# A change to a kernel

A Trainium2 kernel in raw Bass. Each change is traced through the code before it is run; then its result is given, and at the end why.

## The inputs

The reference program's inputs, by name, type and shape:

~~~text
x: float32 [4, 512, 128]
ctx_1024: float32 [4, 154, 128]
mask_BxS2_ff1: float32 [4, 154]
mask_Bx1xSxS2_ff0: float32 [4, 1, 512, 154]
L0_xattn_wq: float32 [128, 128]
L0_xattn_wk: float32 [128, 128]
L0_xattn_wv: float32 [128, 128]
L0_xattn_wo: float32 [128, 128]
L0_xattn_bo: float32 [128]
L0_xattn_ln_gamma: float32 [128]
L0_xattn_ln_beta: float32 [128]
L1_xattn_sa_wq: float32 [128, 128]
L1_xattn_sa_bq: float32 [128]
L1_xattn_sa_wk: float32 [128, 128]
L1_xattn_sa_bk: float32 [128]
L1_xattn_sa_wv: float32 [128, 128]
L1_xattn_sa_bv: float32 [128]
L1_xattn_sa_wo: float32 [128, 128]
L1_xattn_sa_bo: float32 [128]
L1_xattn_ca_wq: float32 [128, 128]
L1_xattn_ca_bq: float32 [128]
L1_xattn_ca_wk: float32 [128, 128]
L1_xattn_ca_bk: float32 [128]
L1_xattn_ca_wv: float32 [128, 128]
L1_xattn_ca_bv: float32 [128]
L1_xattn_ca_wo: float32 [128, 128]
L1_xattn_ca_bo: float32 [128]
L1_xattn_ln1_g: float32 [128]
L1_xattn_ln1_b: float32 [128]
L1_xattn_ln2_g: float32 [128]
L1_xattn_ln2_b: float32 [128]
L1_xattn_ln3_g: float32 [128]
L1_xattn_ln3_b: float32 [128]
L1_xattn_router_w: float32 [128, 8]
L1_xattn_router_b: float32 [8]
L1_xattn_e_w1: float32 [8, 128, 512]
L1_xattn_e_b1: float32 [8, 512]
L1_xattn_e_w2: float32 [8, 512, 128]
L1_xattn_e_b2: float32 [8, 128]
L2_xattn_ln1_g: float32 [128]
L2_xattn_ln1_b: float32 [128]
L2_xattn_ln2_g: float32 [128]
L2_xattn_ln2_b: float32 [128]
L2_xattn_ln3_g: float32 [128]
L2_xattn_ln3_b: float32 [128]
L2_xattn_a1_wq: float32 [128, 128]
L2_xattn_a1_wk: float32 [128, 128]
L2_xattn_a1_wv: float32 [128, 128]
L2_xattn_a1_wo: float32 [128, 128]
L2_xattn_a1_bo: float32 [128]
L2_xattn_a2_wq: float32 [128, 128]
L2_xattn_a2_wk: float32 [128, 128]
L2_xattn_a2_wv: float32 [128, 128]
L2_xattn_a2_wo: float32 [128, 128]
L2_xattn_a2_bo: float32 [128]
L2_xattn_ff_w1: float32 [128, 1024]
L2_xattn_ff_b1: float32 [1024]
L2_xattn_ff_w2: float32 [512, 128]
L2_xattn_ff_b2: float32 [128]
L2_xattn_d_q1: float32 [1]
L2_xattn_d_k1: float32 [1]
L2_xattn_d_v1: float32 [1]
L2_xattn_d_w1: float32 [1]
L2_xattn_d_q2: float32 [1]
L2_xattn_d_k2: float32 [1]
L2_xattn_d_v2: float32 [1]
L2_xattn_d_w2: float32 [1]
L3_xattn_ln1_w: float32 [128]
L3_xattn_ln2_w: float32 [128]
L3_xattn_Wq: float32 [128, 1024]
L3_xattn_Wk: float32 [128, 256]
L3_xattn_Wv: float32 [128, 256]
L3_xattn_Wo: float32 [1024, 128]
L3_xattn_Wgate: float32 [128, 512]
L3_xattn_Wup: float32 [128, 512]
L3_xattn_Wdown: float32 [512, 128]
~~~

## The kernel

This version passes the check below. Parts that the changes do not touch are left out, as marked.

~~~python
import concourse.bass as bass
import numpy as np
from concourse import mybir
from contextlib import ExitStack
B, TOKENS, CTX, D = 4, 512, 154, 128
P = 128
HEADS, HD = 16, 8
TILES = TOKENS // P
CTX_TAIL = CTX - P
GQ_HEADS, KV_HEADS, GQ_HD = 16, 4, 64
EXPERTS, FF = 8, 512
CH = FF // P
# ... lines 13 to 15 left out
GROUPS = HEADS // 4
# ... lines 17 to 26 left out
ROWS = ["L1_xattn_sa_bv", "L1_xattn_ca_bv",
# ... lines 28 to 37 left out
STAGES = 9
L0, SELF, CROSS, MOE, QSELF, QCROSS, FF0, GQA, FF1 = range(STAGES)
EXACT_UNITS, QUANT_UNITS = range(0, 12), range(16, 24)
def stage(u):
    return u // B
# ... lines 43 to 45 left out
    return stage(u) in (L0, CROSS, QCROSS)
# ... lines 47 to 60 left out
STEP_BASE, BLOCKS, BATCHES, BATCH_BASE, FIRST_SLOT = {}, [], [], {}, {}
# ... lines 62 to 72 left out
PER = {u: (5 if is_cross(u) else 10) for u in EXACT_UNITS}
# ... lines 74 to 89 left out
QUANT_BASE, QUANT_STEPS = {}, []
# ... lines 91 to 95 left out
def quant_step(n):
    u, n = QUANT_STEPS[n]
    return (u, n // 4, n % 2, 2 * (n // 2 % 2), 2) if is_cross(u) else (u, n // 8, n % 2, n // 2 % 4, 1)
def at(table, slot, *items):
    table.setdefault(slot, []).extend(items)
def schedule():
    exact, moe, quant, ff0, gqa, ff1 = {}, {}, {}, {}, {}, {}
    before = [("ctx", 0), ("x", 0), ("pads", 0), ("K", 0), ("Q", 0), ("kt", 0)]
    for u in EXACT_UNITS:
        f, per, nxt = FIRST_SLOT[u], PER[u], u + 1
# ... lines 106 to 143 left out
    for k in range(B):
        u, f = 12 + k, 16 * k
        if k:
            items = [(0, "M4a", u - 1), (2, "M4b", u - 1), (3, "M5a", u - 1), (5, "M5b", u - 1), (6, "H", u - 1)]
        else:
            items = [(0, "B", 12), (0, "N1", 11), (1, "N2", 11), (2, "W", 11), (4, "M", 11), (5, "H", 11)]
        if k == 1:
            items += [(7, "zv", u)]
        if k + 1 < B:
            items += [(7, "R1", u + 1), (8, "R2", u + 1), (10, "R3", u + 1), (11, "C", u + 1), (13, "B", u + 1)]
        else:
            items += [(8, "Q", u + 1), (10, "K", u + 1), (12, "V", u + 1)]
        for slot, *item in items:
            at(moe, f + slot, tuple(item))
    for u in QUANT_UNITS:
        f, per = QUANT_BASE[u], QUANT_BASE[u + 1] - QUANT_BASE[u]
        if u == 16:
            for slot, name in ((0, "M4a"), (2, "M4b"), (4, "M5a"), (6, "M5b"), (8, "H")):
                at(quant, f + slot, (name, u - 1))
        else:
            for slot, name in zip((5, 6, 8) if per == 16 else (6, 8, 10), "WMH"):
                at(quant, f + slot, (name, u - 1))
        if u + 1 in QUANT_UNITS:
            for slot, name in zip((9, 11, 12) if per == 16 else (14, 18, 22), "QKV"):
# ... lines 168 to 190 stand in the diff
        at(ff1, 4 * k + 2, ("D", 31 + k))
    return [{0: before}, exact, moe, quant, ff0, gqa, ff1, {0: [("D", 35)]}]
# ... lines 193 to 199 stand in the diff
        for slot in sorted(table):
            for item in table[slot]:
                misc[item] = m
                m += THROUGH_MISC.get(item[0], 0)
# ... lines 204 to 208 left out
def out_of(*item):
    return MISC[item] + THROUGH_MISC[item[0]]
def norm_index(u, second=False):
    return u if u < 12 else 12 + 2 * (u - 12) + second if u < 16 else u + 4
HT_SCALE = ["L0_xattn_ln_gamma", "L1_xattn_ln1_g", "L1_xattn_ln2_g", "L2_xattn_ln1_g",
# ... lines 214 to 217 left out
POST_BIAS = ["L0_xattn_ln_beta", "L1_xattn_ln1_b", "L1_xattn_ln2_b", "L1_xattn_ln3_b"]
NEXT_BIAS = ["L1_xattn_sa_bo", "L1_xattn_ca_bo", None, "L2_xattn_a1_bo", "L2_xattn_a2_bo", "L2_xattn_ff_b2"]
def build(nc, io, out):
# ... lines 221 to 223 left out
    with ctx:
# ... lines 225 to 240 left out
        exp_scale = sb("exp_scale", [P, 2])
# ... lines 242 to 252 left out
        hT = sb("hT", [P, B, TOKENS])
# ... lines 254 to 267 left out
        top_score = sb("top_score", [P, TILES * HEADS])
        minus_top = sb("minus_top", [P, TILES * HEADS])
# ... lines 270 to 285 left out
        def place(area, at):
# ... lines 287 to 306 left out
        gq_wq, gq_wq_rot = put([P, GQ_HEADS * GQ_HD]), put([P, GQ_HEADS * GQ_HD])
        gq_wk, gq_wk_rot = put([P, KV_HEADS, 2 * GQ_HD]), put([P, KV_HEADS, 2 * GQ_HD])
        gq_wv, gq_wo = put([P, KV_HEADS * GQ_HD]), put([P, GQ_HEADS // 2, D])
# ... lines 310 to 343 left out
        gq_oT = put([P, GQ_HEADS // 2, TOKENS])
# ... lines 345 to 355 left out
        misc = ctx.enter_context(nc.psum_tensor("misc", [P, 512], fp32))
        misc_t = misc[:, :].rearrange("p (t d) -> p t d", t=TILES)
# ... lines 358 to 372 left out
        misc_raised = sem("misc_raised")
        misc_read = sem("misc_read")
# ... lines 375 to 413 left out
        quant_top = sem("quant_top")
        quant_top_scaled = sem("quant_top_scaled")
# ... lines 416 to 454 left out
        with nc.Block() as once:
# ... lines 456 to 505 left out
            def _(dve):
# ... lines 507 to 530 left out
                for n in range(2):
                    of, to = ROWS.index(NEXT_BIAS[n]), ROWS.index(POST_BIAS[n])
                    nc.vector.tensor_tensor(rows[:, to, :], rows[:, to, :], rows[:, of, :], ALU.add)
        with nc.Block() as block:
            @block.sync
            def _(sp):
# ... lines 537 to 577 left out
                for b in range(B):
                    sp.wait_ge(ff_added, B + b + 1)
                    sp.dma_start(out_dram[slice(b, b + 1), :, :, :].rearrange("a p t d -> p (a t) d"),
                                 y[:, (FF1 * B + b) % 2, :, :]).then_inc(out_written[b], 16)
# ... lines 582 to 584 left out
            def _(pe):
                def to_misc(m):
                    if m:
                        pe.wait_ge(misc_read, m)
# ... lines 589 to 595 left out
                def wait_features(u):
                    pe.wait_ge(misc_read, out_of("x", u) if stage(u) == L0 else out_of("H", u - B))
                def item(name, u, n=None):
# ... lines 599 to 612 left out
                    elif name == "K":
                        if is_cross(u):
                            pe.wait_ge(misc_read, out_of("ctx", b))
# ... lines 616 to 625 left out
                    elif name == "V":
                        if is_cross(u):
                            pe.wait_ge(misc_read, out_of("ctx", b))
                            tiles, kv = [(0, P), (1, CTX_TAIL)], ctxT[:, b, :]
                        else:
                            wait_features(u)
                            tiles, kv = [(k, P) for k in range(TILES)], hT[:, b, :]
                        for k, rows_k in tiles:
                            ins = nc.tensor.matmul(misc[0:rows_k, k * D:(k + 1) * D], kv[:, k * P:k * P + rows_k],
                                                   w_of(u, 2), start=True, stop=True)
                        ins.then_inc(misc_raised, 1)
                    elif name == "tops":
                        pe.wait_ge(top_split, GROUPS * u + n + 1)
# ... lines 639 to 642 left out
                        ins.then_inc(misc_raised, 1)
                    elif name in ("N1", "N2"):
                        pe.wait_ge(acc_copied, 2 * u + 2)
                        for half in range(2):
# ... lines 647 to 658 stand in the diff
                            pe.wait_ge(misc_read, out_of("N2", u))
                        else:
                            pe.wait_ge(oT_ready, u - 15)
                        for t in range(TILES):
                            ins = nc.tensor.matmul(misc_t[:, t, :], oT[:, t * P:(t + 1) * P], w_of(u, 3),
                                                   start=True, stop=True)
                        ins.then_inc(misc_raised, 1)
                    elif name == "H":
# ... lines 667 to 669 left out
                    elif name == "cnc":
                        pe.wait_ge(ctx_normed, b + 1)
                        raise_context(ctx_n).then_inc(misc_raised, 1)
                    elif name == "R1":
                        wait_features(u)
                        for t in range(TILES):
                            ins = nc.tensor.matmul(misc[:, t * EXPERTS:(t + 1) * EXPERTS], hT[:, b, t * P:(t + 1) * P],
# ... lines 677 to 684 left out
                    elif name == "B":
                        pe.wait_ge(misc_read, out_of("C", u))
                        pe.wait_ge(ff_in, 48)
                        for t in range(TILES):
                            ins = nc.tensor.matmul(misc_t[:, t, :], combineT[:, t * P:(t + 1) * P], e_b2[:, :],
                                                   start=True, stop=True)
                        ins.then_inc(misc_raised, 1)
                    elif name == "gK":
                        pe.wait_ge(misc_read, out_of("cnc", 4 + b))
# ... lines 694 to 697 left out
                    elif name == "gV":
# ... lines 699 to 702 left out
                    elif name == "gt":
                        pe.wait_ge(gq_p_ready, TILES * (GROUPS * b + n + 1))
                        for t in range(TILES):
                            ins = nc.tensor.transpose(misc[:, t * P:(t + 1) * P],
# ... lines 707 to 720 stand in the diff
                    if i == 0:
                        pe.wait_ge(k_stacked, 32 * len(K_TERMS) * (u + 1))
                        pe.wait_ge(q_stacked, 32 * len(Q_TERMS) * (u + 1))
                        if stage(u) == L0:
# ... lines 725 to 746 left out
                def scores_transposed(w):
# ... lines 748 to 750 left out
                    if w == 0 or BLOCKS[w - 1][1] != g:
                        pe.wait_ge(misc_read, out_of("tops", u, g))
# ... lines 753 to 773 left out
                def weigh_batch(n):
# ... lines 775 to 777 left out
                    if b == 0:
                        pe.wait_ge(misc_read, out_of("V", u))
# ... lines 780 to 785 left out
                    for i, ((j, k, q0, c0), src) in enumerate(sorted(pieces, key=lambda z: z[0][1])):
                        src = src[:, c0:c0 + TOKENS - q0]
                        if j is None:
                            of = g % 2 * P
# ... lines 790 to 809 left out
                def up(n):
# ... lines 811 to 814 left out
                    if e == 0:
                        pe.wait_ge(misc_read, out_of("H", 8 + b))
# ... lines 817 to 843 left out
                def scores_quant(i):
                    u, t, a, h, heads = quant_step(i)
# ... lines 846 to 858 left out
                def raise_codes(i):
                    u, t, a, h, heads = quant_step(i)
# ... lines 861 to 863 left out
                    for k in range(TILES):
                        first = k % 2 * CTX + k // 2 * P if is_cross(u) else k * P
                        for j in range(2):
                            of = slice((2 * k + j) * P, (2 * k + j + 1) * P)
# ... lines 868 to 870 left out
                def weigh_pair(n):
                    u, t, _, first, heads = quant_step(2 * n)
# ... lines 873 to 899 left out
                def feed_forward(first, items, w_g, w_u, w_d):
# ... lines 901 to 911 left out
                    for s in range(B * CH):
                        n, k, c = first + s, s // CH, s % CH
                        if c == 0:
                            pe.wait_ge(misc_read, out_of("H", (20 if first == 0 else 28) + k))
# ... lines 916 to 927 left out
                pe.wait_ge(codes_copied, len(QUANT_STEPS))
                pe.wait_ge(quant_exp, len(QUANT_STEPS))
                feed_forward(0, FF0_ITEMS, ff_w1[:, FF:], ff_w1[:, 0:FF], ff_w2)
                def scores_grouped(i):
                    b, g, t = i // GROUPED, i % GROUPED // TILES, i % TILES
                    if t == 0:
                        pe.wait_ge(gq_q_ready, GQ_HEADS // 2 * b + 2 * g + 2)
                        pe.wait_ge(gq_k_ready, KV_HEADS * b + g + 1)
# ... lines 936 to 951 left out
                def weigh_grouped(g, z):
                    n, b = 2 * g + z, g // GROUPS
                    of = slice(g % GROUPS * GQ_HD, (g % GROUPS + 1) * GQ_HD)
                    pe.wait_ge(gq_copied["dve"], 2 * g + 2)
                    pe.wait_ge(gq_copied["act"], 2 * g + 2)
                    pe.wait_ge(misc_read, out_of("gt", 28 + b, g % GROUPS))
                    pe.wait_ge(misc_read, out_of("gV", 28 + b))
                    if n:
                        pe.wait_ge(gq_oT_ready, n)
                    for odd in range(2):
                        nc.tensor.matmul(acc[GQ_HD * odd:GQ_HD * (odd + 1), :], gq_v[:, b % 2, 0, of],
                                         gq_pT[:, g % 2, 2 * z + odd, :], start=True, stop=False)
                    for odd in range(2):
                        r = slice(32 * (2 * z + odd), 32 * (2 * z + odd) + 32)
                        ins = nc.tensor.matmul(acc[GQ_HD * odd:GQ_HD * (odd + 1), :], gq_v[r, b % 2, 1, of],
                                               gq_pT_tail[r, g % 2, :], start=False, stop=True)
                    ins.then_inc(gq_weighed, 1)
                pe.wait_ge(gate_ready, B * CH)
                pe.wait_ge(ff_h_ready, B * CH)
# ... lines 971 to 986 stand in the diff
                pe.wait_ge(gq_copied["dve"], GROUPED * B // 2)
                feed_forward(B * CH, FF1_ITEMS, w_gate, w_up, w_down)
            @block.scalar
            def _(act):
# ... lines 991 to 993 left out
                def item(name, u, n=None):
# ... lines 995 to 1000 left out
                    elif name == "x":
                        act.wait_ge(misc_raised, m + 1)
                        nc.scalar.copy(hT[:, b, :], misc[:, :]).then_inc(misc_read, 1)
                    elif name == "K" and u in EXACT_UNITS:
# ... lines 1005 to 1012 left out
                        if is_cross(u):
                            act.wait_ge(misc_read, out_of("ctx", b))
# ... lines 1015 to 1030 left out
                    elif name == "H":
                        act.wait_ge(misc_raised, m + 1)
                        scale = col(HT_SCALE[stage(u)])
# ... lines 1034 to 1052 left out
                    elif name == "gV":
                        if b:
                            act.wait_ge(misc_raised, out_of("gV", u - 1))
                        tail_four(ctx_nT[:, b, P:CTX], 2 * B + b + 1)
                        act.wait_ge(misc_raised, m + 1)
                        if b >= 2:
                            act.wait_ge(gq_weighed, 2 * GROUPS * (b - 1))
                        nc.scalar.copy(gq_v[:, b % 2, :, :].rearrange("p a d -> p (a d)"), misc[:, :])\
                            .then_inc(misc_read, 1)
                def copy_acc(u, half):
                    act.wait_ge(weighed, BATCH_BASE[u] + (2 if is_cross(u) else 6) * (half + 1))
                    if half == 0 and u:
                        act.wait_ge(misc_raised, out_of("N2", u - 1))
# ... lines 1066 to 1069 left out
                for w, (u, g, _, pieces) in enumerate(BLOCKS):
# ... lines 1071 to 1084 left out
                    for it in EXACT_ITEMS.get(w, ()):
                        item(*it)
# ... lines 1087 to 1096 left out
                for s in range(2 * EXPERTS * B):
                    n, half = s // 2, s % 2
                    if n + 1 < EXPERTS * B:
                        expert((n + 1) * CH + 2 * half)
# ... lines 1101 to 1112 stand in the diff
                            of = slice(z * width, (z + 1) * width)
                            ins = nc.scalar.activation(probs[:, i % 2, j, of], score[i % 2][:, j, of], ACT.Exp,
                                                       bias=minus_top[:, at_col:at_col + 1],
                                                       scale=exp_scale[:, stage(u) - QSELF:stage(u) - QSELF + 1],
                                                       accum_out=total[:, at_col:at_col + 1])
                    ins.then_inc(quant_exp, 1)
                    for it in QUANT_ITEMS.get(i, ()):
                        item(*it)
                def gates(first, items, func):
                    for s in range(B * CH):
                        n, c = first + s, s % CH
# ... lines 1124 to 1126 left out
                        bias = ffb_cols[:, CH + c:CH + c + 1] if first == 0 else 0.0
# ... lines 1128 to 1139 left out
                for i in range(GROUPED * B + 8):
                    if i < GROUPED * B:
# ... lines 1142 to 1145 left out
                        for h in range(4):
                            at_col = t * HEADS + 4 * g + h
                            ins = nc.scalar.activation(gq_exp_p[:, i % 3, h, :], shifted[:, i % 3, h, :],
                                                       ACT.Exp, bias=minus_top[:, at_col:at_col + 1],
# ... lines 1150 to 1153 left out
                        copy_probs(v)
                    for z in range(2):
                        n = i - 6 - z
                        if n >= 0 and n % TILES == 0 and n < GROUPED * B:
# ... lines 1158 to 1167 stand in the diff
                order = [0]
                def then(ins):
                    order[0] += 1
                    ins.then_inc(dve_order, 1)
                    dve.wait_ge(dve_order, order[0])
                def statistics(u, src, second=False):
                    for t in range(TILES):
                        ins = nc.vector.bn_stats(stats[:, t, :], src[:, t, :])
                    then(ins)
                    for t in range(TILES):
                        ins = nc.vector.bn_aggr(moments[:, t, :], stats[:, t, :])
                    then(ins)
                    if stage(u) in (FF0, GQA):
                        then(nc.vector.tensor_tensor(spread[:, :], moments[:, :, 0], moments[:, :, 0], ALU.mult))
                        then(nc.vector.tensor_tensor(spread[:, :], spread[:, :], moments[:, :, 1], ALU.add))
                        ins = nc.vector.tensor_scalar(spread[:, :], spread[:, :], 1e-6, None, ALU.add)
                    else:
                        ins = nc.vector.tensor_scalar(spread[:, :], moments[:, :, 1], 1e-5, None, ALU.add)
                    ins.then_inc(stats_ready, 1)
                def normalise(u, src, second=False):
                    n = norm_index(u, second)
                    dve.wait_ge(rstd_ready, n + 1)
                    if u:
                        if not second:
                            dve.wait_ge(misc_raised, out_of("H", u - 1))
# ... lines 1193 to 1207 left out
                def spread_values(u, dst, src, i, j=None):
                    r = slice(src.start_partition(), src.start_partition() + src.shape[0])
                    def heads(z):
# ... lines 1211 to 1219 left out
                def item(name, u, n=None):
# ... lines 1221 to 1224 left out
                    if name == "K" and u in EXACT_UNITS:
                        width = CTX if is_cross(u) else TOKENS
                        if stage(u) == L0:
# ... lines 1228 to 1231 left out
                            nc.vector.tensor_tensor(parts["k"][:, 0, 0:width], misc[:, 0:width], pad_rep[:, b, :],
                                                    ALU.mult).then_inc(misc_read, 1)
# ... lines 1234 to 1255 left out
                    elif name == "N2":
                        dve.wait_ge(misc_raised, m + 1)
                        dve.wait_ge(misc_read, out_of("N1", u))
                        nc.vector.tensor_tensor(oT[:, :], misc[:, :], inv_sum, ALU.mult).then_inc(misc_read, 1)
                    elif name == "W":
# ... lines 1261 to 1266 left out
                        nc.vector.tensor_tensor(dst, misc_t, x[:, b, :, :], ALU.add).then_inc(misc_read, 1)
# ... lines 1268 to 1304 left out
                    elif name == "cnb":
                        dve.wait_ge(ctx_rstd_ready, b + 1)
                        if b:
                            dve.wait_ge(misc_raised, out_of("cnc", u - 1))
# ... lines 1309 to 1336 left out
                    elif name == "R3":
# ... lines 1338 to 1347 left out
                        nc.vector.tensor_tensor(combine[:, u % 2, :, :], combine[:, u % 2, :, :], combine2[:, :, :],
                                                ALU.add).then_inc(combine_ready, 1)
                    elif name == "B":
                        dve.wait_ge(misc_raised, m + 1)
                        dve.wait_ge(x_ready, norm_index(u - B) + 1)
                        nc.vector.tensor_tensor(y[:, u % 2, :, :], misc_t, x[:, b, :, :], ALU.add).then_inc(misc_read, 1)
                    elif name == "Q" and u in QUANT_UNITS:
                        dve.wait_ge(misc_raised, m + 1)
                        nc.vector.tensor_scalar(q_round, misc[:, :], inv_sizes[:, size:size + 1], ROUND,
                                                ALU.mult, ALU.add).then_inc(misc_read, 1)
                        dve.wait_ge(misc_read, m + 1)
                        then(nc.vector.tensor_scalar(q_round, q_round, ROUND - 128.0, ROUND + 127.0, ALU.max, ALU.min))
                        nc.vector.tensor_scalar(qT_codes[:, u % 2, :], q_round, -ROUND, None, ALU.add).then_inc(q_coded, 1)
                    elif name == "K" and u in QUANT_UNITS:
                        width = CTX if is_cross(u) else TOKENS
                        dve.wait_ge(misc_raised, m + 1)
                        nc.vector.tensor_scalar(k_round[:, 0:width], misc[:, 0:width], inv_sizes[:, size + 1:size + 2], ROUND,
                                                ALU.mult, ALU.add).then_inc(misc_read, 1)
# ... lines 1366 to 1372 left out
                    elif name == "V" and u in QUANT_UNITS:
# ... lines 1374 to 1381 left out
                        for k, rows_k in tiles:
                            then(nc.vector.tensor_scalar(v_round[0:rows_k, k, :], v_round[0:rows_k, k, :], ROUND - 128.0,
                                                         ROUND + 127.0, ALU.max, ALU.min))
                            for i in range(4):
                                if is_cross(u):
                                    to = v_quant_tail[0:rows_k, u % 2, :, :] if k else v_quant[:, u % 2, 0, :, :]
                                    to = to.rearrange("p (j i) c -> p j i c", i=4)
                                    of = v_round[0:rows_k, k, :].rearrange("p (j i d) -> p j i d", i=4, d=HD)
                                else:
                                    to = v_quant[:, u % 2, :, :, :].rearrange("p t (j i) c -> p (t j) i c", i=4)
                                    of = v_round.rearrange("p t (j i d) -> p (t j) i d", i=4, d=HD)
                                ins = nc.vector.tensor_scalar(to[:, :, i, HD * i:HD * (i + 1)], of[:, :, i, :], -ROUND, None,
                                                              ALU.add)
                        ins.then_inc(v_coded, 1)
                    elif name == "gK":
# ... lines 1397 to 1399 left out
                        nc.vector.scalar_tensor_tensor(out=k_turn[:, 0, :], in0=misc[:, 0:CTX], scalar=up, in1=cs,
                                                       op0=ALU.mult, op1=ALU.mult)
                        nc.vector.scalar_tensor_tensor(out=k_turn[:, 1, :], in0=misc[:, CTX:2 * CTX], scalar=up, in1=sn,
                                                       op0=ALU.mult, op1=ALU.mult).then_inc(misc_read, 1)
                        dve.wait_ge(misc_read, m + 1)
                        nc.vector.tensor_tensor(gq_kT[:, b % 2, n, :], k_turn[:, 0, :], k_turn[:, 1, :], ALU.add)\
                            .then_inc(gq_k_ready, 1)
                        dve.wait_ge(gq_k_ready, KV_HEADS * b + n + 1)
                    elif name == "gt":
                        dve.wait_ge(misc_raised, m + 1)
# ... lines 1410 to 1424 stand in the diff
                    dve.wait_ge(scores_ready, at_step + 1)
                    tops = minus_top[:, :].rearrange("p (t h) -> p h t", h=HEADS)[:, 2 * c:2 * c + 2, :]
                    if is_cross(u):
# ... lines 1428 to 1432 left out
                def split_tops(u, g):
                    tops = minus_top[:, :].rearrange("p (t h) -> p t h", h=HEADS)[:, :, 4 * g:4 * g + 4]
                    to = top_cols[:, g % 2, :, :, :]
                    dve.wait_ge(top_ready, STEP_BASE[u] + PER_GROUP[u] * (g + 1))
                    if GROUPS * u + g >= 2:
                        two_before = GROUPS * u + g - 2
                        dve.wait_ge(misc_raised, out_of("tops", two_before // GROUPS, two_before % GROUPS))
# ... lines 1440 to 1455 left out
                for s in range(2 * EXPERTS * B):
                    n, half = s // 2, s % 2
                    u, e = 12 + n // EXPERTS, n % EXPERTS
                    if half:
                        dve.wait_ge(down_raised, n + 1)
                        dve.wait_ge(misc_read, out_of("B", u))
# ... lines 1462 to 1470 left out
                def of_step(z, i):
                    u, t, a, h, heads = quant_step(i)
                    z = z[:, :].rearrange("p (t x j i) -> p t x j i", x=2, j=2, i=4)[:, t, a, :, h:h + heads]
                    return z if heads > 1 else z.rearrange("p j i -> p (j i)")
                def copy_codes(i):
# ... lines 1476 to 1478 left out
                    nc.vector.tensor_scalar(pT_codes[:, i % CODE_SLOTS, :, :].rearrange("p k q -> p (k q)"),
                                            trans[i % 2][:, :].bitcast(fp16)[:, 0:2 * P * TILES],
                                            -HALF_ROUND, 255.0, ALU.add, ALU.min).then_inc(codes_copied, 1)
                quant_steps = len(QUANT_STEPS)
                for i in range(quant_steps + QUANT_LAG + 2):
                    if i < quant_steps:
# ... lines 1485 to 1488 left out
                        nc.vector.tensor_reduce(of_step(top_score, i), src, axis=AX.X, op=ALU.max,
                                                negate=True).then_inc(quant_top, 1)
# ... lines 1491 to 1498 left out
                    if i in QUANT_LAST:
                        u = QUANT_LAST[i]
                        dve.wait_ge(pair_weighed, QUANT_BASE[u + 1] // 2)
                        of = stage(u) - QSELF
# ... lines 1503 to 1533 left out
                for i in range(GROUPED * B + 8):
                    if i < GROUPED * B:
# ... lines 1536 to 1542 left out
                        for h in range(4):
                            z, odd = h // 2, h % 2
                            ins = nc.vector.tensor_tensor_reduce(
                                out=shifted[:, i % 3, h, :], in0=score[i % 2][:, odd, z * CTX:(z + 1) * CTX],
                                in1=mask_add[:, b % 2, t, :], scale=1.0, scalar=-3.0e38, op0=ALU.add, op1=ALU.max,
                                accum_out=top_score[:, at_col + h:at_col + h + 1])
# ... lines 1549 to 1554 stand in the diff
                        dve.wait_ge(gq_exp, i)
                        nc.vector.reciprocal(inv_total[:, at_col:at_col + 4], total[:, at_col:at_col + 4]).then_inc(gq_inv, 1)
# ... lines 1557 to 1564 stand in the diff
            def _(pool):
                order = [0]
                def then(ins):
                    order[0] += 1
# ... lines 1569 to 1573 left out
                def based(u, name):
                    return nc.gpsimd.tensor_tensor(x[:, seq(u), :, :], x[:, seq(u), :, :], row_all(name), ALU.add)
                def item(name, u, n=None):
                    b = seq(u)
                    if name == "x":
                        pool.wait_ge(misc_raised, out_of("x", u))
# ... lines 1580 to 1598 left out
                    elif name == "kt":
                        pool.wait_ge(k_stacked, 32 * len(K_TERMS) * (u + 1))
                        two = k_half_ctx[:, u % 2, :, :, :].rearrange("p s (g z) k -> p g z s k", z=2)
                        for s in range(2):
                            r = slice(s * STACK, (s + 1) * STACK)
                            for z in range(2):
                                of = z * P + 64 * z + 32 * s
                                ins = nc.gpsimd.tensor_copy(k_tail[r, u % 2, :, of:of + CTX_TAIL], two[r, :, z, s, P:CTX])
                                if not (s and z):
                                    then(ins)
                        ins.then_inc(k_tail_ready, 1)
                        pool.wait_ge(k_tail_ready, b + 1 + (B if stage(u) == CROSS else 0))
                    elif name == "zk":
# ... lines 1612 to 1618 stand in the diff
                    elif name in ("M", "M4b") and u < 16:
                        k = norm_index(u)
                        pool.wait_ge(normed_ready, TILES * (k + 1))
                        then(nc.gpsimd.tensor_tensor(x[:, b, :, :], normed[:, :, :], row_all(POST_NORMS[stage(u)]), ALU.mult))
                        based(u, POST_BIAS[stage(u)]).then_inc(x_ready, 1)
                        pool.wait_ge(x_ready, k + 1)
                    elif name in ("M", "M5b") and u < 24:
# ... lines 1626 to 1633 left out
                    elif name == "zv":
                        pool.wait_ge(misc_raised, out_of("W", 11))
                        nc.gpsimd.memset(v_quant.rearrange("p a t h c -> p (a t h c)").bitcast(fp32), 0.0)
                        nc.gpsimd.memset(v_quant_tail.rearrange("p a h c -> p (a h c)").bitcast(fp32), 0.0)\
                            .then_inc(v_quant_cleared, 1)
                        pool.wait_ge(v_quant_cleared, 1)
                    elif name == "zg":
# ... lines 1641 to 1648 stand in the diff
                    for slot in sorted(table):
                        for it in table[slot]:
                            item(*it)
                def of_step(z, i):
                    u, t, a, h, heads = quant_step(i)
                    z = z[:, :].rearrange("p (t x j i) -> p t x j i", x=2, j=2, i=4)[:, t, a, :, h:h + heads]
# ... lines 1655 to 1665 stand in the diff
                        pool.wait_ge(quant_inv, i)
                        if not is_cross(u):
                            then(nc.gpsimd.tensor_scalar(of_step(inv_total, i - 1), of_step(inv_total, i - 1),
                                                         inv_sizes[:, 3:4], None, ALU.mult))
                        if i >= 3:
                            pool.wait_ge(codes_raised, i - 2)
                        for j in range(2):
                            for z in range(heads):
                                at_col = t * HEADS + 4 * (2 * a + j) + h + z
                                of = slice(z * width, (z + 1) * width)
                                ins = nc.gpsimd.tensor_scalar(codes[:, (i - 1) % 2, j, of], probs[:, (i - 1) % 2, j, of],
                                                              inv_total[:, at_col:at_col + 1], HALF_ROUND, ALU.mult, ALU.add)
                        ins.then_inc(codes_ready, 1)
                    for it in QUANT_ITEMS.get(i, ()):
                        item(*it)
                for slot in sorted(FF0_ITEMS):
                    for it in FF0_ITEMS[slot]:
                        item(*it)
                for i in range(GROUPED * B + 8):
                    if 1 <= i < GROUPED * B + 1:
# ... lines 1686 to 1690 left out
                        if t == 0 and v >= 2 * TILES:
                            before = v // TILES - 2
                            pool.wait_ge(misc_raised, out_of("gt", 28 + before // GROUPS, before % GROUPS))
                        at_col = t * HEADS + 4 * g
                        inv = inv_total[:, at_col:at_col + 4].unsqueeze(2)
                        nc.gpsimd.tensor_tensor(gq_p[:, v % 2, :, :], gq_exp_p[:, v % 3, :, 0:P],
# ... lines 1697 to 1704 stand in the diff
def constants():
    c = {}
    c["ident"] = np.eye(P, dtype=np.float32)
    q, k = np.arange(P)[:, None], np.arange(P)[None, :]
# ... lines 1709 to 1753 left out
~~~

## The check

Each version is built for the chip and then run in the instruction-level simulator with its race detector on. The run must end, and the outputs must be finite and agree with the reference within bounds. A version can fail by a data race, a semaphore race, a deadlock, NaN or inf, wrong values, a read of memory that it has not written, or a refusal by the build. The simulator fills memory that was never written with NaN and refuses most reads of bytes that still belong to an earlier tile.

## Change 1, to the kernel above

~~~diff
--- before.py
+++ after.py
@@ -168,23 +168,36 @@
                 at(quant, f + slot, (name, u + 1))
     for slot, *items in ((0, ("W", 23), ("zg", 24)), (1, ("gK", 28, 0)), (2, ("M", 23)), (3, ("gK", 28, 1)), (4, ("H", 23)),
                          (5, ("gK", 28, 2)), (6, ("D", 24)), (7, ("gK", 28, 3)), (8, ("M", 24)), (9, ("H", 24), ("gV", 28)),
-                         (10, ("D", 25)), (11, ("gq", 28, 0)), (12, ("M", 25)), (13, ("H", 25)), (14, ("D", 26)),
-                         (15, ("gq", 28, 1))):
+                         (10, ("D", 25), ("gqa", 28, 0)), (11, ("gqb", 28, 0)), (12, ("M", 25)), (13, ("H", 25)),
+                         (14, ("D", 26), ("gqa", 28, 1)), (15, ("gqb", 28, 1))):
         at(ff0, slot, *items)
+    def queries(v, first, places):
+        for n, place in enumerate(places):
+            yield place, "gqb" if n % 2 else "gqa", v, first + n // 2
     for k in range(B):
         u, f = 28 + k, GROUPED * k
+        nxt = u + 1 if k + 1 < B else None
         if k:
-            items = [(5, "W", u - 1), (6, "M", u - 1), (8, "H", u - 1)]
+            items = [((4, 0), "Wt", u - 1, 0), ((4, 2), "Wt", u - 1, 1), ((5, 0), "Wt", u - 1, 2), ((5, 2), "Wt", u - 1, 3),
+                     ((7, 2), "M", u - 1), ((9, 2), "H", u - 1)]
+            if nxt:
+                items += [((0, 0), "gK", nxt, 0), ((2, 0), "gK", nxt, 1), ((3, 0), "gK", nxt, 2), ((3, 2), "gK", nxt, 3),
+                          ((10, 0), "gV", nxt)]
+                items += queries(nxt, 0, ((0, 1), (0, 2), (1, 0), (1, 2), (8, 0), (8, 1), (8, 2), (9, 0), (11, 0), (12, 0),
+                                          (12, 1), (12, 2), (13, 0), (13, 2), (14, 0), (15, 0)))
         else:
-            items = [(0, "M", 26), (1, "D", 27), (2, "H", 26), (3, "M", 27), (5, "H", 27)]
-            items += [(slot, "gq", u, c) for slot, c in ((0, 2), (2, 3), (4, 4), (6, 5), (8, 6), (9, 7))]
-        items += [(4 * g + 5, "gt", u, g) for g in range(KV_HEADS)]
-        if k + 1 < B:
-            items += [(slot, "gK", u + 1, g) for g, slot in enumerate((0, 2, 3, 4))] + [(9, "gV", u + 1)]
-            items += [(slot, "gq", u + 1, c) for c, slot in enumerate((10, 10, 11, 12, 13, 14, 14, 15))]
-        for slot, *item in items:
-            at(gqa, f + slot, tuple(item))
-    at(ff1, 0, ("W", 31))
+            items = [((0, 0), "M", 26), ((1, 0), "D", 27), ((2, 0), "H", 26), ((3, 0), "M", 27), ((6, 0), "H", 27)]
+            items += queries(u, 2, ((0, 1), (0, 2), (1, 1), (1, 2), (4, 0), (4, 2), (5, 0), (5, 2), (7, 0), (7, 2), (8, 1),
+                                    (8, 2)))
+            items += [((2, 1), "gK", nxt, 0), ((2, 2), "gK", nxt, 1), ((3, 1), "gK", nxt, 2), ((3, 2), "gK", nxt, 3),
+                      ((8, 0), "gV", nxt)]
+            items += queries(nxt, 0, ((9, 0), (9, 2), (10, 0), (10, 2), (11, 0), (11, 2), (12, 0), (12, 1), (12, 2), (13, 0),
+                                      (13, 2), (14, 0), (14, 1), (14, 2), (15, 0), (15, 2)))
+        items += [((4 * g + 5, 1), "gt", u, g) for g in range(KV_HEADS)]
+        for (slot, place), *item in items:
+            at(gqa, 3 * (f + slot) + place, tuple(item))
+    for t in range(TILES):
+        at(ff1, t // 2, ("Wt", 31, t))
     at(ff1, 3, ("M", 31))
     at(ff1, 6, ("H", 31))
     for k in range(1, B):
@@ -193,7 +206,7 @@
 SCHEDULE = schedule()
 BEFORE, EXACT_ITEMS, MOE_ITEMS, QUANT_ITEMS, FF0_ITEMS, GQA_ITEMS, FF1_ITEMS, AFTER = SCHEDULE
 THROUGH_MISC = {"ctx": 1, "x": 1, "K": 1, "Q": 1, "V": 1, "tops": 1, "N1": 1, "N2": 1,
-                "W": 1, "H": 1, "cnc": 1, "R1": 1, "C": 1, "B": 1, "gK": 1, "gV": 1, "gq": 2, "gt": 1}
+                "W": 1, "H": 1, "cnc": 1, "R1": 1, "C": 1, "B": 1, "gK": 1, "gV": 1, "gqa": 1, "gqb": 1, "gt": 1, "Wt": 1}
 def count_items():
     misc, m = {}, 0
     for table in SCHEDULE:
@@ -647,12 +660,11 @@
                             ins = nc.tensor.matmul(misc[:, :], norm_sel[:, (2 if name == "N1" else 0) + half, :],
                                                    acc_sb[half], start=(half == 0), stop=(half == 1))
                         ins.then_inc(misc_raised, 1)
-                    elif name == "W" and stage(u) == GQA:
+                    elif name == "Wt":
                         pe.wait_ge(gq_oT_ready, GQ_HEADS // 2 * (b + 1))
-                        for t in range(TILES):
-                            for c in range(GQ_HEADS // 2):
-                                ins = nc.tensor.matmul(misc_t[:, t, :], gq_oT[:, c, t * P:(t + 1) * P], gq_wo[:, c, :],
-                                                       start=(c == 0), stop=(c == GQ_HEADS // 2 - 1))
+                        for c in range(GQ_HEADS // 2):
+                            ins = nc.tensor.matmul(misc[:, 0:D], gq_oT[:, c, n * P:(n + 1) * P], gq_wo[:, c, :],
+                                                   start=(c == 0), stop=(c == GQ_HEADS // 2 - 1))
                         ins.then_inc(misc_raised, 1)
                     elif name == "W":
                         if u < 12:
@@ -707,14 +719,10 @@
                                                       gq_p_tail[:, n % 2, t, :, :].rearrange("p h k -> p (h k)"),
                                                       ident[:, :])
                         ins.then_inc(misc_raised, 1)
-                    elif name == "gq":
+                    elif name in ("gqa", "gqb"):
                         wait_features(u)
-                        of = slice(n * P, (n + 1) * P)
-                        nc.tensor.matmul(misc[:, :], gq_wq[:, of], hT[:, b, :], start=True, stop=True)\
-                            .then_inc(misc_raised, 1)
-                        to_misc(m + 1)
-                        nc.tensor.matmul(misc[:, :], gq_wq_rot[:, of], hT[:, b, :], start=True, stop=True)\
-                            .then_inc(misc_raised, 1)
+                        nc.tensor.matmul(misc[:, :], (gq_wq if name == "gqa" else gq_wq_rot)[:, n * P:(n + 1) * P],
+                                         hT[:, b, :], start=True, stop=True).then_inc(misc_raised, 1)
                 def scores_exact(u, i):
                     c, n = exact_steps(u)[i]
                     at_step = STEP_BASE[u] + i
@@ -971,16 +979,20 @@
                 for i in range(GROUPED * B + 8):
                     if i < GROUPED * B:
                         scores_grouped(i)
+                    for it in GQA_ITEMS.get(3 * i, ()):
+                        item(*it)
                     v = i - GROUPED_LAG
                     if 0 <= v < GROUPED * B:
                         if v < 2:
                             pe.wait_ge(ff_added, B - 1 + v)
                         raise_probs(v)
+                    for it in GQA_ITEMS.get(3 * i + 1, ()):
+                        item(*it)
                     for z in range(2):
                         n = i - 6 - z
                         if n >= 0 and n % TILES == 0 and n < GROUPED * B:
                             weigh_grouped(n // TILES, z)
-                    for it in GQA_ITEMS.get(i, ()):
+                    for it in GQA_ITEMS.get(3 * i + 2, ()):
                         item(*it)
                 pe.wait_ge(gq_top, GROUPED * B)
                 pe.wait_ge(gq_copied["act"], GROUPED * B // 2)
@@ -1101,12 +1113,20 @@
                         expert((n + 1) * CH + 2 * half + 1)
                     for it in MOE_ITEMS.get(s, ()):
                         item(*it)
+                def of_step(z, i):
+                    u, t, a, h, heads = quant_step(i)
+                    z = z[:, :].rearrange("p (t x j i) -> p t x j i", x=2, j=2, i=4)[:, t, a, :, h:h + heads]
+                    return z if heads > 1 else z.rearrange("p j i -> p (j i)")
                 for i in range(len(QUANT_STEPS)):
                     u, t, a, h, heads = quant_step(i)
                     width = CTX if is_cross(u) else TOKENS
-                    act.wait_ge(quant_top_scaled, i + 1)
+                    of = stage(u) - QSELF
+                    act.wait_ge(quant_top, i + 1)
+                    nc.scalar.activation(of_step(minus_top, i), of_step(top_score, i), ACT.Copy,
+                                         scale=exp_scale[:, of:of + 1]).then_inc(quant_top_scaled, 1)
                     if i >= 2:
                         act.wait_ge(codes_ready, i - 1)
+                    act.wait_ge(quant_top_scaled, i + 1)
                     for j in range(2):
                         for z in range(heads):
                             at_col = t * HEADS + 4 * (2 * a + j) + h + z
@@ -1158,10 +1178,11 @@
                             g = n // TILES
                             act.wait_ge(gq_weighed, 2 * g + z + 1)
                             if g % GROUPS == 0 and z == 0 and g:
-                                act.wait_ge(misc_raised, out_of("W", 28 + g // GROUPS - 1))
+                                act.wait_ge(misc_raised, out_of("Wt", 28 + g // GROUPS - 1, TILES - 1))
                             nc.scalar.copy(gq_oT[:, 2 * (g % GROUPS) + z, :], acc[:, :]).then_inc(gq_oT_ready, 1)
-                    for it in GQA_ITEMS.get(i, ()):
-                        item(*it)
+                    for place in range(3 * i, 3 * i + 3):
+                        for it in GQA_ITEMS.get(place, ()):
+                            item(*it)
                 gates(B * CH, FF1_ITEMS, ACT.Silu)
             @block.vector
             def _(dve):
@@ -1410,15 +1431,22 @@
                         if GROUPS * b + n >= 2:
                             dve.wait_ge(gq_weighed, 2 * (GROUPS * b + n) - 2)
                         nc.vector.tensor_copy(gq_pT_tail[:, n % 2, :], misc[:, :]).then_inc(misc_read, 1)
-                    elif name == "gq":
+                    elif name == "gqa":
                         dve.wait_ge(misc_raised, m + 1)
                         nc.vector.tensor_tensor(gq_qT[:, b % 2, n, :], misc[:, :], rope[:, 0, :], ALU.mult)\
                             .then_inc(misc_read, 1)
-                        dve.wait_ge(misc_raised, m + 2)
+                    elif name == "gqb":
+                        dve.wait_ge(misc_raised, m + 1)
                         if 8 * b + n >= 2:
                             dve.wait_ge(gq_q_ready, 8 * b + n - 1)
                         nc.vector.tensor_tensor(turn[:, n % 2, :], misc[:, :], rope[:, 1, :], ALU.mult)\
                             .then_inc(misc_read, 1)
+                    elif name == "Wt":
+                        dve.wait_ge(misc_raised, m + 1)
+                        nc.vector.tensor_tensor(x[:, b, n, :], misc[:, 0:D], x[:, b, n, :], ALU.add).then_inc(misc_read, 1)
+                        if n == TILES - 1:
+                            dve.wait_ge(misc_read, m + 1)
+                            statistics(u, x[:, b, :, :])
                 def top_exact(u, i):
                     c, n = exact_steps(u)[i]
                     at_step = STEP_BASE[u] + i
@@ -1549,6 +1577,8 @@
                         then(ins)
                         nc.vector.tensor_scalar(minus_top[:, at_col:at_col + 4], top_score[:, at_col:at_col + 4], -1.0, None,
                                                 ALU.mult).then_inc(gq_top, 1)
+                    for it in GQA_ITEMS.get(3 * i, ()):
+                        item(*it)
                     if 1 <= i < GROUPED * B + 1:
                         g, t = (i - 1) % GROUPED // TILES, (i - 1) % TILES
                         at_col = t * HEADS + 4 * g
@@ -1557,8 +1587,9 @@
                     v = i - GROUPED_LAG
                     if v % 2 == 0 and 0 <= v < GROUPED * B:
                         copy_probs(v)
-                    for it in GQA_ITEMS.get(i, ()):
-                        item(*it)
+                    for place in (3 * i + 1, 3 * i + 2):
+                        for it in GQA_ITEMS.get(place, ()):
+                            item(*it)
                 feed_forward(B * CH, FF1_ITEMS)
                 item("D", 35)
             @block.gpsimd
@@ -1612,7 +1643,7 @@
                         nc.gpsimd.memset(k_half.rearrange("p a s c k -> p (a s c k)").bitcast(fp32), 0.0)\
                             .then_inc(k_half_cleared, 1)
                         pool.wait_ge(k_half_cleared, 1)
-                    elif name in ("W", "M4a", "D") and stage(u) != FF1:
+                    elif name in ("W", "M4a", "D") and stage(u) != FF1 or name == "Wt" and n == TILES - 1:
                         deviations(norm_index(u))
                     elif name == "M5a":
                         deviations(norm_index(u, True))
@@ -1641,8 +1672,8 @@
                         pool.wait_ge(misc_raised, out_of("W", 23))
                         nc.gpsimd.memset(gq_p_tail, 0.0).then_inc(gq_p_cleared, 1)
                         pool.wait_ge(gq_p_cleared, 1)
-                    elif name == "gq":
-                        pool.wait_ge(misc_read, out_of("gq", u, n))
+                    elif name == "gqb":
+                        pool.wait_ge(misc_read, out_of("gqb", u, n))
                         nc.gpsimd.tensor_tensor(gq_qT[:, b % 2, n, :], gq_qT[:, b % 2, n, :], turn[:, n % 2, :], ALU.add)\
                             .then_inc(gq_q_ready, 1)
                 for table in (BEFORE, EXACT_ITEMS, MOE_ITEMS):
@@ -1655,11 +1686,6 @@
                     return z if heads > 1 else z.rearrange("p j i -> p (j i)")
                 quant_steps = len(QUANT_STEPS)
                 for i in range(quant_steps + 1):
-                    if i < quant_steps:
-                        of = stage(QUANT_STEPS[i][0]) - QSELF
-                        pool.wait_ge(quant_top, i + 1)
-                        nc.gpsimd.tensor_scalar(of_step(minus_top, i), of_step(top_score, i), exp_scale[:, of:of + 1],
-                                                None, ALU.mult).then_inc(quant_top_scaled, 1)
                     if i:
                         u, t, a, h, heads = quant_step(i - 1)
                         width = CTX if is_cross(u) else TOKENS
@@ -1697,8 +1723,9 @@
                                                 inv.to_broadcast([P, 4, P]), ALU.mult)
                         nc.gpsimd.tensor_tensor(gq_p_tail[:, g % 2, t, :, 0:CTX_TAIL], gq_exp_p[:, v % 3, :, P:CTX],
                                                 inv.to_broadcast([P, 4, CTX_TAIL]), ALU.mult).then_inc(gq_p_ready, 1)
-                    for it in GQA_ITEMS.get(i, ()):
-                        item(*it)
+                    for place in range(3 * i, 3 * i + 3):
+                        for it in GQA_ITEMS.get(place, ()):
+                            item(*it)
                 for slot in sorted(FF1_ITEMS):
                     for it in FF1_ITEMS[slot]:
                         item(*it)
~~~

### Trace

**Step 1. Hunks in order.**
- `schedule()`: `gq` splits into `gqa`/`gqb`. GQA items get keys `3 * (f + slot) + place`. `W` 28..31 becomes four `Wt`.
- `THROUGH_MISC`: one misc use each for `gqa`, `gqb`, `Wt`.
- PE items: `Wt` writes `misc[:, 0:D]`; `gqa`/`gqb` make one matmul each.
- PE GQA loop: items after `scores_grouped`, after `raise_probs`, after `weigh_grouped`.
- ACT quant loop: scales `top_score` into `minus_top`, increments `quant_top_scaled`.
- ACT GQA loop: guard names `Wt`; all three places at the end.
- DVE items `gqa`, `gqb`, `Wt`; DVE loop has place 0 before the reciprocal, places 1 and 2 after `copy_probs`.
- Pool: `deviations` on the last `Wt`, `gqb` add, scaling removed, three places at the end.

**Step 2. Numbering.** `count_items` walks sorted keys, and all four engines walk ascending places, so all share one order. `gt` of group 3 falls at slot 17 place 1, between the next sequence's (1,0) and (1,2). The last is at 3*65+1, inside the 72 iterations. `queries` yields (place, name, v, c): 16 places give c 0..7, and 12 places from 2 give c 2..7. With FF0's c 0 and 1, sequence 0 has eight. Every gqb follows its gqa.

**Step 3. Are queries and keys in time?** `gq_q_ready >= 8b+2g+2`. Sequence 0: g=1 at i=4 needs 4, and c3 ends at (1,2). g=2 at i=8 needs 6, and c5 ends at (5,2). g=3 at i=12 needs 8, and c7 ends at (8,2). Later sequences finish at slot 15 of the one before, and Pool's add there precedes nothing PE needs until g=3. Keys finish by (3,2). These waits can be met.

**Step 4. Can DVE place 0 deadlock with Pool?** DVE's gqb waits `gq_q_ready >= 8b + n - 1`, Pool's add for n-2. Pool in iteration i first needs the reciprocal of i-1, which DVE issues after place 0 of i. A place-0 gqb therefore must wait only on Pool items of iteration i-1 or older. For k≥1: (9,0) c3 needs c1 from slot 1; (12,0) c4 needs c2 from slot 8; (15,0) c7 needs c5 from slot 12. For k=0: (13,0) c4 needs c2 from slot 11; (14,0) c5 needs c3 from slot 12. All older. M27 at (3,0) needs Pool's D27 of iteration 1, also older.

**Step 5. Can PE's early places deadlock with ACT?** ACT runs its items after `act.wait_ge(gq_weighed, 2 * g + z + 1)`, met by PE's weigh, which comes after place 1. The danger is an ACT-read item at place 0 followed by a PE item at place 1 when i%4 is 2 or 3 and i≥6.
- H26 at (2,0), then gK (2,1): i=2 has n<0, no weigh.
- H27 at (6,0): i=6 does weigh n=0, but the next misc item is (7,0), after the weigh.
- gV29 at (8,0), then gqa at (8,1): n is 2 and 1, neither a multiple of 4. ACT's probability copy needs a raise that PE issues before place 1.
- gV at (10,0) for k=1, 2: i=26 weighs n=20; the next item is (11,0).
- H at (9,2), then gV at (10,0): iteration 9 has no oT copy.

No cycle closes.

**Step 6. Wt against gq_oT.** For k=1, `Wt` 28 waits `gq_oT_ready >= 8`. Group 3 is weighed at i=18 and 19, and ACT copies then. PE's first Wt is at i=20. ACT overwrites `gq_oT` from i=22 after `out_of("Wt", 28, 3)`, raised at i=21. The last sequence ends at i=67, before FF1. In FF1 slots 0 and 1 hold two Wt each, read by DVE; the passing FF0 had two misc uses, also read by DVE, in slots 11 and 15. The inner waits of `feed_forward` are left out.

**Step 7. Wt values and races.** Each Wt has its own `start=(c == 0)` group over 128 columns, and only those are read. PE starts the next after the read count, so bank use alternates. DVE adds tile n to `x[:, b, n, :]`. Before `statistics`, `dve.wait_ge(misc_read, m + 1)` covers all four writes, since each raise waited on the previous read. `stats_ready` rises once per sequence and Pool's `deviations` runs once, at n == 3. M follows at (7,2), two iterations later. The old W destination and the M source are in unprinted lines; the residual x fits them.

**Step 8. Buffer reuse.** gqa(30,0) at i=16 overwrites `gq_qT[:, 0, 0]`, last read by scores 0..3. DVE waits on a matmul issued after scores 15; the Trainium skill's TensorE page says matmuls complete in program order. gK(30) is the same. gV(30) at i=26 waits `gq_weighed >= 8`, reached at i=19; gV(31) waits 16. H28 overwrites `hT[:, 0]` after every gq28 matmul. gqa30 at i=16 needs H26, read at i=2; gqa31 needs H27 from i=6. `turn` has two slots, guarded by step 4's wait. Pool's add waits on the gqb read, which follows the gqa read in the misc chain.

**Step 9. FF0.** gqa at slot 10 follows gV, read by ACT in slot 9; H23 in slot 4 followed by gK in slot 5 is the same adjacency. D25 comes first on DVE, but PE only blocks at slot 11's gqb. Slot 14 follows H25 in 13 likewise.

**Step 10. Scaling on ACT.** `act.wait_ge(quant_top, i + 1)` orders the DVE write of `top_score`. The scaled result is used as a bias pointer, a same-engine read after write that needs a semaphore; `act.wait_ge(quant_top_scaled, i + 1)` stands before the Exp. Copy computes scale*in with a [P,1] pointer scale, which the Trainium skill's ScalarE page allows, on SBUF operands; no bias is given. `of_step` has Pool's shapes, [P,2,2] or [P,2]. Within the quant loop, earlier readers of those `minus_top` columns are ACT's own Exps. DVE's rewrite of `top_score` comes a sequence's steps later, behind a score that needed `quant_exp`. `exp_scale` was already read by ACT here.

**Step 11. Removed Pool wait.** Pool's `quant_top` wait goes with its scaling. The codes step still waits `quant_inv >= i`, which depends on the exponentials. Printed items such as M and zg have their own waits. `quant_top_scaled` keeps a single incrementing engine.

**Step 12. Weighing.** No fault was found. The riskiest new access is ACT's pointer-bias read of `minus_top`, closed by the `quant_top_scaled` wait; the riskiest order is gV29 before (8,1), closed by n not being a multiple of 4. Left-out lines (the `feed_forward` bodies, DVE's old W) leave some doubt. The forecast is that the check passes.

Verdict before the run: it passes the check (chance of passing: 83 in 100).

### Result

The version deadlocked.

~~~text
DeadlockException: Deadlock detected!
simulate(): machine quiescent with 15 timeline(s) still parked — deadlock:
  Core 0: PE waits for ACT, ACT waits for PE.
  Core 0: PE is stuck at I-11311 (Matmult, kernel.py:712): tail4_ready (Sem122) is 10 and must be >= 11. ACT I-15621 (TensorCopy, kernel.py:1004) would add 1, but comes 1 instruction after I-15619, where ACT is stuck; 1 more instruction would add to it.
  Core 0: ACT is stuck at I-15619 (TensorCopy, kernel.py:1182): gq_weighed (Sem186) is 10 and must be >= 11. PE I-11327 (Matmult, kernel.py:974) would add 1, but comes 12 instructions after I-11311, where PE is stuck; 21 more instructions would add to it.
  Core 0: DVE is stuck at I-20703 (EventSemaphore, just before kernel.py:1559): gq_p_raised (Sem183) is 24 and must be >= 25. PE I-11318 (Matmult, kernel.py:958) would add 1, but comes 6 instructions after I-11311, where PE is stuck; 39 more instructions would add to it.
  Core 0: PL is stuck at I-23066 (EventSemaphore, just before kernel.py:1722): gq_inv (Sem181) is 26 and must be >= 27. DVE I-20716 (Reciprocal, kernel.py:1586) would add 1, but comes 13 instructions after I-20703, where DVE is stuck; 37 more i
~~~

## Trying a fix

PE and ACT wait for each other. PE needs `tail4_ready` at 11, the count `2 * B + b + 1` in ACT's `gV` for b=2, sequence 30. That item sits at `((10, 0), "gV", nxt)`, iteration 26. ACT runs all its places last, and first needs `gq_weighed` at 11: n = 26 - 6 = 20, g = 5, z = 0, so 2*5+0+1. PE issues that weigh only after place 0, where it is stuck. DVE's `gq_p_raised` wait for 25 and PL's `gq_inv` wait for 27 follow; the message is cut there. The same line would block iteration 42 for sequence 31. PE's `gV` must follow the weigh, so place 2 is right; splitting ACT's items would move more. `gV` 29 at (8,0) meets no weigh and can stay.

~~~diff
--- before.py
+++ after.py
@@ -183,5 +183,5 @@
             if nxt:
                 items += [((0, 0), "gK", nxt, 0), ((2, 0), "gK", nxt, 1), ((3, 0), "gK", nxt, 2), ((3, 2), "gK", nxt, 3),
-                          ((10, 0), "gV", nxt)]
+                          ((10, 2), "gV", nxt)]
                 items += queries(nxt, 0, ((0, 1), (0, 2), (1, 0), (1, 2), (8, 0), (8, 1), (8, 2), (9, 0), (11, 0), (12, 0),
                                           (12, 1), (12, 2), (13, 0), (13, 2), (14, 0), (15, 0)))
~~~

At place 2 of iterations 26 and 42 PE has already issued the weigh that ACT's copy needs, so ACT reaches `tail_four` and releases PE. The misc order is unchanged: H at (9,2) comes before and gqa at (11,0) after, so no count moves, and no space is added. The remaining risk is a fault this one hid, above all in FF1, where two `Wt` share a slot inside the left-out `feed_forward` bodies, or in the unprinted norm lines. Chance of passing: 82 in 100.

The patched version passed the check.

The run confirms that moving `gV` to (10,2) removes the deadlock, and that no second fault in FF1 or the norm lines fails the check; the patched version was not run on a chip. The patch cures the fault. It gives up only the early place of `gV` 30 and `gV` 31 on PE, which now follow the weighing step in iterations 26 and 42. The printed code shows no other place to mend.

## Why change 1 failed

The rule comes from the code: each engine runs its stream in order, so an item may wait only for an increment that the other engine can reach without this engine's later instructions. In the passing kernel `gV` stood in slot 9, and PE ran every item of an iteration after `weigh_grouped`, so ACT's wait for the weighing was always met first. A chip would likely hang too (not run), since the Trainium skill's hang page names unsatisfiable semaphore waits as a cause.

The trace in hindsight. Step 5 went wrong. It reached the exact place, "gV at (10,0) for k=1, 2: i=26 weighs n=20; the next item is (11,0)", and closed it.

It assumed that ACT matters to PE only as the reader that frees misc for the next item. Nobody asked what ACT produces for the gV matmul itself. The printed ACT item answers: `tail_four(...)` stands before `act.wait_ge(misc_raised, m + 1)`, so ACT prepares an operand before it waits for PE's result. PE's matching wait is not printed, but the numbered tail call points to it.

Step 12 repeated the error by ranking gV 29 before (8,1) as the riskiest order; that one is harmless, and the patched version passes with it in place. The recounts in steps 2, 4 and 6 hold.

To carry over. When items move earlier within one engine's iteration while another engine still runs them at its end, check for each moved item both who frees its output bank and which engine prepares its inputs inside the same item, against every wait that engine meets first.
